# A change to a kernel

A Trainium2 kernel in raw Bass. Each change is traced through the code before it is run; then its result is given, and at the end why.

## The inputs

From the reference program:

~~~python
kernel_name = 'mk_macaron_d1_jaxref_r8_966a44'
_drawn_inputs = setup_inputs
def setup_inputs(seed: int=0):
    np.random.seed(seed)
    _w = jnp.asarray
    def _L0_attn_setup():
        import jax, jax.numpy as jnp
        import numpy as np
        HIDDEN = 256
        KEY_DIM = 256
        NUM_HEADS = 16
        EPS = 1e-05
        def rms_norm(x, w, eps=EPS):
            ms = jnp.mean(x * x, axis=-1, keepdims=True)
            return x * jax.lax.rsqrt(ms + eps) * w
        key = jax.random.key(seed)
        ks = jax.random.split(key, 6)
        bound = 1.0 / np.sqrt(HIDDEN)
        x = jax.random.normal(ks[0], (2, 256, HIDDEN), dtype=jnp.float32)
        rms_w = jnp.ones((HIDDEN,), dtype=jnp.float32)
        Wq = jax.random.uniform(ks[1], (HIDDEN, KEY_DIM), jnp.float32, -bound, bound)
        Wk = jax.random.uniform(ks[2], (HIDDEN, KEY_DIM), jnp.float32, -bound, bound)
        Wv = jax.random.uniform(ks[3], (HIDDEN, KEY_DIM), jnp.float32, -bound, bound)
        Wo = jax.random.uniform(ks[4], (KEY_DIM, HIDDEN), jnp.float32, -bound, bound)
        return {'x': x, 'rms_w': rms_w, 'Wq': Wq, 'Wk': Wk, 'Wv': Wv, 'Wo': Wo}
    _L0_attn_in = _L0_attn_setup()
    def _L0_ffn_setup():
        import jax, jax.numpy as jnp
        import numpy as np
        B, S, D, FF, E = (4, 256, 256, 1024, 2)
        key = jax.random.key(seed)
        k0, k1, k2, k3, k4 = jax.random.split(key, 5)
        s = 0.02
        return {'hidden_states': jax.random.normal(k0, (B, S, D), jnp.float32), 'gate_w': jax.random.normal(k1, (E, D), jnp.float32) * s, 'w_gate': jax.random.normal(k2, (E, FF, D), jnp.float32) * s, 'w_up': jax.random.normal(k3, (E, FF, D), jnp.float32) * s, 'w_down': jax.random.normal(k4, (E, D, FF), jnp.float32) * s}
    _L0_ffn_in = _L0_ffn_setup()
    _d = {'L0_attn_x': _L0_attn_in['x'], 'L0_attn_rms_w': _L0_attn_in['rms_w'], 'L0_attn_Wq': _L0_attn_in['Wq'], 'L0_attn_Wk': _L0_attn_in['Wk'], 'L0_attn_Wv': _L0_attn_in['Wv'], 'L0_attn_Wo': _L0_attn_in['Wo'], 'L0_ffn_gate_w': _L0_ffn_in['gate_w'], 'L0_ffn_w_gate': _L0_ffn_in['w_gate'], 'L0_ffn_w_up': _L0_ffn_in['w_up'], 'L0_ffn_w_down': _L0_ffn_in['w_down']}
    _x0 = _d['L0_attn_x']
    _d['L0_attn_x'] = jax.random.normal(jax.random.fold_in(jax.random.key(seed), 1), (8, 512, 256), dtype=_x0.dtype)
    del _x0
    return _d
def setup_inputs(seed=0):
    import zlib
    import numpy as np
    out = dict(_drawn_inputs(seed))
    spreads = {'L0_attn_rms_w': (1.0, 0.6)}
    factors = {'L0_attn_Wq': 8.0,
     'L0_attn_Wk': 8.0,
     'L0_attn_Wv': 2.836,
     'L0_attn_Wo': 2.777,
     'L0_ffn_gate_w': 5.196,
     'L0_ffn_w_gate': 3.817,
     'L0_ffn_w_up': 3.774,
     'L0_ffn_w_down': 3.773}
    for name, (base, spread) in spreads.items():
        noise = np.random.default_rng([zlib.crc32(name.encode()), seed]).standard_normal(out[name].shape)
        drawn = base * np.exp(spread * noise) if base else spread * noise
        out[name] = jnp.asarray(drawn.astype(out[name].dtype))
    for name, factor in factors.items():
        out[name] = (out[name] * factor).astype(out[name].dtype)
    return out
~~~

## The kernel

This version passes the check below. Parts that the changes do not touch are left out, as marked.

~~~python
from contextlib import ExitStack
import concourse.bass as bass
from concourse import mybir
F32 = mybir.dt.float32
F32R = mybir.dt.float32r
BF16 = mybir.dt.bfloat16
F16 = mybir.dt.float16
ALU = mybir.AluOpType
ACT = mybir.ActivationFunctionType
P = 128
B, S, D = 8, 512, 256
E, FF = 2, 1024
H = 16
HD = D // H
T = S // P
KB = D // P
FB = FF // P
UNITS = E * FB
EPS = 1e-5
QSCALE = -1.0 / 16.0
HUGE = 3e38
TWO_ONES = 1.0 + 0x3F80 / 2**23
QPART = [0, 1, 2, 0, 1, 0]
KPART = [0, 0, 0, 1, 1, 2]
ROWS = HD * len(QPART)
VW = 3 * HD + 1
FILLS = 3 * H
GROUPS = 2
HG = H // GROUPS
PER_SLOT = 5
WQ, WK, WV, WO = 0, D, 2 * D, 3 * D
PIECES = 3 * E + 1
STAGES = 4
S_FILLS = [[(3, 0)], [(2, 0), (0, 384)], [(1, 0)]]
ST_FILLS = [[(0, 0)], [(1, 0), (3, 384)], [(2, 0)]]
ST_WIDTH = [512, 512, 256]
DVE_LINKS = {"start": 8, "A0": 0, "A": 28, "B0": 14, "B": 14, "B7": 6}
POOL_LINKS = {"start": 5, "A0": 0, "A": 1, "B0": 6, "B": 6, "B7": 5}
def half_a(k, ffn, attend):
    extra = [[] for _ in range(UNITS)]
    fills = []
    if attend:
        for f in range(FILLS + 2):
            now = []
            if f < FILLS:
                now += [("scores_t", f), ("exp", f), ("causal", f)]
            if 1 <= f <= FILLS:
                now += [("p_split", f - 1)]
            if f >= 2:
                now += [("pv", f - 2)]
                if (f - 2) % (3 * HG) == 3 * HG - 1:
                    now += [("o_norm", (f - 2) // (3 * HG))]
            fills.append(now)
        extra[12] += [("transpose", "o")]
        extra[13] += [("out_proj", 0), ("out_proj", 1), ("stats", "second"), ("norm", "second")]
        extra[14] += [("transpose", "second"), ("route_a", "second")]
        extra[15] += [("route_b", "second")]
    if ffn and isinstance(k, int) and k == 0:
        for n, s in ((2, 0), (3, 2), (4, 3), (5, 5), (6, 6)):
            extra[s] += [("weights", n)]
    return steps("A", k, ffn, extra, fills, 1)
def half_b(k, ffn, project, ahead):
    extra = [[] for _ in range(UNITS)]
    fills = []
    if project:
        extra[0] += [("stats", "attn"), ("norm", "attn")]
        extra[1] += [("transpose", "attn")]
        extra[2] += [("proj", 0), ("proj", 1), ("proj_rest", 0), ("proj_rest", 1), ("qk_in", 0)]
        extra[3] += [("proj", 2), ("proj", 3), ("proj_rest", 2), ("proj_rest", 3), ("qk_in", 1)]
        extra[4] += [("proj", 4), ("proj", 5), ("proj_rest", 4), ("proj_rest", 5)]
        fills = [[("scores", f)] for f in range(FILLS)]
        if ahead:
            extra[8] += [("stats", "first"), ("norm", "first")]
            extra[9] += [("transpose", "first"), ("route_a", "first")]
            extra[10] += [("route_b", "first")]
        extra[15] += [("row_max", 0)]
    return steps("B", k, ffn, extra, fills, 5)
def steps(half, k, ffn, extra, fills, first):
    out = []
    fills = list(fills)
    pending = not (isinstance(k, int) and (half, k) in (("A", 0), ("A", 1), ("B", B)))
    for s in range(UNITS):
        def fill():
            if s >= first and fills:
                out.extend(fills.pop(0))
        down = s > 0 and ffn or s == 0 and pending
        for kb in range(KB):
            if ffn:
                out.append(("gate", s, kb))
            if kb == 0:
                fill()
        for kb in range(KB):
            if ffn:
                out.append(("up", s, kb))
            fill()
        for i in range(T):
            if down:
                out.append(("down", s - 1, i))
            if i % 2:
                fill()
        if down and s in (0, FB):
            out.append(("x_update", s - 1))
        out.extend(extra[s])
        if ffn:
            out.append(("h_split", s))
    while fills:
        out.extend(fills.pop(0))
    return out
class Round:
    def __init__(self, k):
        self.k = k
        self.fixed = isinstance(k, int)
        self.first = self.fixed and k == 0
        self.last = self.fixed and k == B
    def unit(self, half):
        if half == "A":
            return 0 if self.first else 32 * self.k - 16
        return 240 if self.last else 16 if self.first else 32 * self.k
    def batch(self, half):
        return self.k - 1 if half == "A" else self.k
    def transposed(self, what):
        if what == "first":
            return 2 if self.first else 4 * self.k + 2
        if what == "attn":
            return 1 if self.first else 4 * self.k + 1
        short = 1 if self.last else 0
        return 4 * self.k - 1 - short if what == "o" else 4 * self.k - short
    def normed(self, what):
        if what == "first":
            return 2 if self.first else 3 * self.k + 2
        if what == "attn":
            return 1 if self.first else 3 * self.k + 1
        return 3 * self.k - (1 if self.last else 0)
    def routed(self, what):
        if what == "first":
            return 1 if self.first else 2 * self.k + 1
        return 2 * self.k - (1 if self.last else 0)
class Start(Round):
    def __init__(self):
        Round.__init__(self, 0)
    def transposed(self, what):
        return 0
    def normed(self, what):
        return 0
    def routed(self, what):
        return 0
class Links:
    def __init__(self, eng, sem, per_part):
        self.eng, self.sem, self.per = eng, sem, per_part
        self.base, self.n, self.part = 0, 0, "start"
# ... lines 151 to 157 left out
        before = p["start"]
# ... lines 159 to 167 left out
def macaron(nc, x, rms_w, gate_w, w_gate, w_up, w_down, w_attn, out):
    with ExitStack() as ctx:
        def sb(name, shape, dt):
            return ctx.enter_context(nc.sbuf_tensor(name, shape, dt))
        def sem(name):
            return ctx.enter_context(nc.semaphore(name))
# ... lines 174 to 182 left out
        x_b = sb("x_b", [P, T, D], F32)
        x_c = sb("x_c", [P, T, D], F32)
# ... lines 185 to 191 left out
        qt = sb("qt", [P, H, S], BF16)
        kt = sb("kt", [P, H, S], BF16)
        v_parts = sb("v_parts", [P, T, H, VW], BF16)
        p_words, split_words, o_words = 2 * S, 3 * S, T * HG * VW
        area = sb("area", [P, p_words + split_words + o_words], F32)
        p_f32 = area[:, 0:p_words].rearrange("p (r n) -> p r n", r=2)
        p_f16 = area[:, p_words:p_words + split_words].bitcast(F16)
        p_hi = p_f16[:, 0:3 * S].rearrange("p (r n) -> p r n", r=3)
        p_lo = p_f16[:, 3 * S:6 * S].rearrange("p (r n) -> p r n", r=3)
        o_raw = area[:, p_words + split_words:].rearrange("p (i h c) -> p i h c", i=T, h=HG)
        xn = area[:, 0:T * D].rearrange("p (i d) -> p i d", i=T)
        rest = area[:, 0:2 * S].rearrange("p (r n) -> p r n", r=2)
        qk_parts = area[:, 2 * S:2 * S + 6 * S].bitcast(BF16).rearrange("p (c r n) -> p c r n", c=4, r=3)
        ident = sb("ident", [P, P], F32)
        mask = sb("mask", [P, S], BF16)
        w_diff = sb("w_diff", [P, 2, D], F32)
        rms_col = sb("rms_col", [P, KB], F32)
        minus_half = sb("minus_half", [P, T], F32)
        bn6 = sb("bn6", [P, T, 6], F32)
        mean_var = sb("mean_var", [P, T, 2], F32)
        rstd = sb("rstd", [P, T], F32)
        rms_scale = sb("rms_scale", [P, T], F32)
        tmp_pool = sb("tmp_pool", [P, T], F32)
        dlogit = sb("dlogit", [P, T], F32)
        neg_abs = sb("neg_abs", [P, T], F32)
        e_abs = sb("e_abs", [P, T], F32)
        prob = sb("prob", [P, T], F32)
        coef_a = sb("coef_a", [P, E, T], F32)
        coef_b = sb("coef_b", [P, E, T], F32)
        row_min = sb("row_min", [P, P], F32)
        max_parts = sb("max_parts", [P, 3, P], BF16)
        junk = w_diff[:, 1, :]
        recip = sb("recip", [P, T, HG], F32)
        ps_g = ctx.enter_context(nc.psum_tensor("ps_g", [P, S], F32))
        ps_u = ctx.enter_context(nc.psum_tensor("ps_u", [P, S], F32))
        ps_y = ctx.enter_context(nc.psum_tensor("ps_y", [P, T, D], F32))
        ps_t = ctx.enter_context(nc.psum_tensor("ps_t", [P, KB, S], F32))
        ps_r = ctx.enter_context(nc.psum_tensor("ps_r", [P, 2, S], F32))
        ps_o = ps_t[:, 1, 0:T * VW]
        ps_m = ps_t[:, 0, 0:P]
        qk_scratch = nc.dram_tensor("qk_scratch", [4, 3, HG, HD, S], BF16, kind="Internal").ap()
        max_scratch = nc.dram_tensor("max_scratch", [3, T, H, P], BF16, kind="Internal").ap()
        w_in = [sem(f"w_in{n}") for n in range(PIECES)]
        small_in, x_in, x_out = sem("small_in"), sem("x_in"), sem("x_out")
        qk_saved, max_saved, max_in = sem("qk_saved"), sem("max_saved"), sem("max_in")
        qk_loaded = [sem(f"qk_loaded{g}") for g in range(GROUPS)]
        const_ready, ones_ready, diff_ready = sem("const_ready"), sem("ones_ready"), sem("diff_ready")
        w_hi_done, w_ready = sem("w_hi_done"), sem("w_ready")
        stats_done, rstd_done, xn_ready = sem("stats_done"), sem("rstd_done"), sem("xn_ready")
# ... lines 241 to 246 left out
        proj_done, part1_done, rest_done, part2_done, part3_done = (
            sem("proj_done"), sem("part1_done"), sem("rest_done"), sem("part2_done"), sem("part3_done"))
# ... lines 249 to 251 left out
        p_hi_done, p_lo_done, pv_done = sem("p_hi_done"), sem("p_lo_done"), sem("pv_done")
        o_copied, o_normed, wo_done, x_c_ready = sem("o_copied"), sem("o_normed"), sem("wo_done"), sem("x_c_ready")
# ... lines 254 to 262 left out
        def flat(ap):
            return ap.rearrange("p a b -> p (a b)")
        def xt_of(what):
            return (xt_a_hi, xt_a_lo) if what in ("first", "attn") else (xt_b_hi, xt_b_lo)
        def source(what):
            return {"first": x_a, "attn": x_b, "second": x_c}[what]
        def diag(ap):
            return ap.rearrange("p (a b) -> p a b", b=P)[:, 0:4:3, :]
# ... lines 271 to 303 left out
        def met(eng):
            eng.sem_inc(met_waits[eng], 1)
        def down_unit(half, r, s):
            base = r.unit("B") if half == "end" else r.unit(half)
            return base + s, s % UNITS
        @block.sync
        def _(sp):
            def batch_view(ap, n):
                return ap[bass.ds(n, 1)].rearrange("o (i p) d -> p (o i) d", p=P)
            sp.dma_start(x_a[:], batch_view(x, 0)).then_inc(x_in, 16)
            sp.dma_start(w_diff[:], gate_w.partition_broadcast(P)).then_inc(small_in, 16)
            sp.dma_start(rms_col[:], rms_w).then_inc(small_in, 16)
            for n in range(PIECES):
                if n >= STAGES:
                    sp.wait_ge(w_ready, n - STAGES + 1)
                sp.dma_start(stage[n % STAGES], flat(raw[n])).then_inc(w_in[n], 16)
            def emit(half, r, st):
                a = r.batch(half) if half != "end" else None
                if st[0] == "x_update":
                    u, s = down_unit(half, r, st[1])
                    if s != UNITS - 1:
                        return
                    if half == "B":
                        if not (r.last or r.fixed and r.k == B - 1):
                            sp.wait_ge(x_updated, 2 * pass_of(r, "A") + 2)
                            met(sp)
                            sp.dma_start(x_a[:], batch_view(x, r.k + 1)).then_inc(x_in, 16)
                    else:
                        done = 15 if half == "end" else None
                        n = B - 1 if half == "end" else r.k - 2
                        if half == "end":
                            sp.wait_ge(x_updated, 2 * (done + 1))
                        else:
                            sp.wait_ge(x_updated, 2 * (2 * r.k - 2) + 2)
                            met(sp)
                        sp.dma_start(batch_view(out, n), x_c[:]).then_inc(x_out, 16)
                elif st[0] == "proj_rest" and st[1] < 4:
                    c = st[1]
                    sp.wait_ge(part3_done, 6 * a + c + 1)
                    sp.dma_start(qk_scratch[c].rearrange("r h d t -> (h d) r t"),
                                 qk_parts[:, c]).then_inc(qk_saved, 16)
                elif st[0] == "qk_in":
                    g = st[1]
                    sp.wait_ge(qk_saved, 16 * (4 * a + 2 * g + 2))
                    met(sp)
                    if g == 0:
                        if r.first:
                            sp.wait_ge(w_ready, PIECES)
                        else:
                            sp.wait_ge(st_done, FILLS * a)
                    for n in range(len(QPART)):
                        rows = slice(HD * n, HD * n + HD)
                        heads = slice(HG * g, HG * g + HG)
                        sp.dma_start(qt[rows, heads, :], qk_scratch[2 * g, QPART[n]].rearrange(
                            "h d t -> d h t")).then_inc(qk_loaded[g], 16)
                        sp.dma_start(kt[rows, heads, :], qk_scratch[2 * g + 1, KPART[n]].rearrange(
                            "h d t -> d h t")).then_inc(qk_loaded[g], 16)
                elif st[0] == "row_max":
                    sp.wait_ge(max_parts_done, a + 1)
                    sp.dma_start(max_scratch.rearrange("r i h s -> (i h) r s"),
                                 max_parts[0:T * H]).then_inc(max_saved, 16)
                    sp.wait_ge(max_saved, 16 * (a + 1))
                    for n in range(3):
                        sp.dma_start(qt[ROWS + n:ROWS + n + 1].rearrange("o h (i s) -> o h i s", i=T),
                                     max_scratch[n:n + 1].rearrange("o i h s -> o h i s")
                                     ).then_inc(max_in, 16)
# ... lines 370 to 372 left out
        def _(pool):
            link = Links(pool, pool_link, POOL_LINKS)
            link(pool.memset(ident[:], 0.0))
            link(pool.affine_select(out=ident[:], in_=ident[:], compare_op=ALU.not_equal, fill=1.0,
                                    base=0, pattern=[[-1, P]], channel_multiplier=1))
            link(pool.memset(mask[:], 0.0))
            link(pool.affine_select(out=mask[:, S - P:S], in_=mask[:, S - P:S], compare_op=ALU.is_ge,
                                    fill=HUGE, base=0, pattern=[[-1, P]], channel_multiplier=1))
            pool.memset(minus_half[:], -0.5)
            pool.memset(v_parts[:], 1.0)
            pool.memset(row_min[:], 0.0).then_inc(const_ready, 1)
            pool.wait_ge(const_ready, 1)
            def emit(half, r, st):
                if st[0] == "stats":
                    n = r.normed(st[1])
                    pool.wait_ge(stats_done, n + 1)
                    met(pool)
                    var = mean_var[:, :, 1]
                    link(pool.tensor_scalar(tmp_pool[:], var, EPS, None, ALU.add))
                    ins = pool.tensor_tensor(rstd[:], tmp_pool[:], minus_half[:], ALU.pow)
                    if st[1] == "attn":
                        link(ins)
                        link(pool.tensor_tensor(tmp_pool[:], rstd[:], rstd[:], ALU.mult))
                        link(pool.tensor_tensor(tmp_pool[:], tmp_pool[:], var, ALU.mult))
                        met(pool)
                        link(pool.tensor_scalar(tmp_pool[:], tmp_pool[:], EPS, None, ALU.add))
                        ins = pool.tensor_tensor(rms_scale[:], tmp_pool[:], minus_half[:], ALU.pow)
                    ins.then_inc(rstd_done, 1)
                elif st[0] == "weights" and st[1] == PIECES - 1:
                    pool.wait_ge(w_ready, PIECES)
                    pool.wait_ge(h_lo_done, 12)
                    pool.memset(kt[ROWS:ROWS + 3].bitcast(F32), TWO_ONES).then_inc(ones_ready, 1)
                    pool.wait_ge(ones_ready, 1)
                elif st[0] == "h_split":
                    u = r.unit(half) + st[1]
                    pool.wait_ge(h_hi_done, u + 1)
                    for c in (slice(0, S // 2), slice(S // 2, S)):
                        pool.tensor_tensor(h_lo[:, c], hid[:, st[1] % 2, c], h_hi[:, c].bitcast(F32),
                                           ALU.subtract).then_inc(h_lo_done, 1)
                elif st[0] == "causal":
                    f = st[1]
                    pool.wait_ge(exp_done, FILLS * r.batch(half) + f + 1)
                    met(pool)
                    p = p_f32[:, f % 2, :]
                    p = diag(p) if f % 3 == 1 else p[:, 0:P]
                    pool.affine_select(out=p, in_=p, compare_op=ALU.is_ge, fill=0.0, base=0,
                                       pattern=[[0, 2], [1, P]] if f % 3 == 1 else [[1, P]],
                                       channel_multiplier=-1).then_inc(causal_done, 1)
            for st in start_stages:
                emit("start", Start(), st)
            run(pool, emit, link.enter)
        @block.scalar
        def _(act):
            def emit(half, r, st):
                what = st[0]
                if what == "weights":
                    n = st[1]
                    act.wait_ge(w_in[n], 16)
                    act.activation(flat(split[n][0]), stage[n % STAGES], ACT.Copy).then_inc(w_hi_done, 1)
                elif what == "transpose":
                    n = r.transposed(st[1])
                    if half == "start" or r.first and st[1] == "attn":
                        act.wait_ge(small_in, 32)
                    for kb in range(KB):
                        act.wait_ge(t_done, 2 * n + kb + 1)
                        scale = rms_col[:, kb:kb + 1] if st[1] == "attn" else 1.0
                        act.activation(xt_of(st[1])[0][:, kb, :], ps_t[:, kb, :], ACT.Copy,
# ... lines 440 to 464 left out
                elif what == "proj_rest":
# ... lines 466 to 469 left out
                    else:
                        act.activation(v_parts[:, 2 * (c - 4):2 * (c - 4) + 2, :, HD:2 * HD],
                                       rest[:, c % 2, :].rearrange("p (i h d) -> p i h d", i=2, h=H),
                                       ACT.Copy).then_inc(part2_done, 1)
                elif what == "exp":
                    a, f = r.batch(half), st[1]
                    act.wait_ge(st_done, FILLS * a + f + 1)
                    if f >= 2 or not (r.fixed and r.k == 1):
                        act.wait_ge(p_lo_done, FILLS * a + f - 1)
                    n = ST_WIDTH[f % 3]
                    act.activation(p_f32[:, f % 2, 0:n], ps_r[:, f % 2, 0:n], ACT.Exp,
                                   scale=-1.0).then_inc(exp_done, 1)
                elif what == "p_split" and st[1] % 3:
                    a, f = r.batch(half), st[1]
                    act.wait_ge(causal_done, FILLS * a + f + 1)
                    if f >= 3 or not (r.fixed and r.k == 1):
                        act.wait_ge(pv_done, FILLS * a + f - 2)
                    n = ST_WIDTH[f % 3]
                    act.activation(p_hi[:, f % 3, 0:n], p_f32[:, f % 2, 0:n], ACT.Copy).then_inc(p_hi_done, 1)
                elif what == "pv" and st[1] % 3 == 2:
                    a, h = r.batch(half), st[1] // 3
                    act.wait_ge(pv_done, FILLS * a + 3 * h + 3)
                    if h % HG == 0:
                        act.wait_ge(o_normed, 2 * a + h // HG)
                    act.activation(o_raw[:, :, h % HG, :], ps_o.rearrange("p (i c) -> p i c", i=T),
                                   ACT.Copy).then_inc(o_copied, 1)
            for st in start_stages:
                emit("start", Start(), st)
            run(act, emit)
        @block.vector
        def _(dve):
            link = Links(dve, dve_link, DVE_LINKS)
            dve.wait_ge(small_in, 32)
            dve.tensor_tensor(w_diff[:, 0, :], w_diff[:, 0, :], w_diff[:, 1, :],
                              ALU.subtract).then_inc(diff_ready, 1)
            dve.wait_ge(diff_ready, 1)
            def emit(half, r, st):
                what = st[0]
# ... lines 508 to 512 left out
                elif what == "stats":
# ... lines 514 to 524 left out
                    for i in range(T):
                        ins = dve.bn_aggr(mean_var[:, i, :], bn6[:, i, :])
                    ins.then_inc(stats_done, 1)
                elif what == "norm":
                    src = source(st[1])
                    dve.wait_ge(stats_done, r.normed(st[1]) + 1)
                    dve.wait_ge(rstd_done, r.normed(st[1]) + 1)
                    if st[1] == "second":
                        dve.wait_ge(p_lo_done, FILLS * (r.batch(half) + 1))
                    elif st[1] == "first" and half == "B":
                        dve.wait_ge(part3_done, 6 * r.batch(half) + 6)
                    for i in range(T):
                        ins = dve.tensor_scalar(xn[:, i, :], src[:, i, :], mean_var[:, i, 0:1],
                                                rstd[:, i:i + 1], ALU.subtract, ALU.mult)
                    if st[1] == "attn":
                        link(ins)
                        link(dve.tensor_tensor(flat(x_b[:]), flat(x_b[:]), flat(xn), ALU.add))
                        for i in range(T):
                            ins = dve.tensor_scalar(xn[:, i, :], xn[:, i, :], rms_scale[:, i:i + 1], None,
                                                    ALU.mult)
                    ins.then_inc(xn_ready, 1)
                elif what == "transpose":
                    n = r.transposed(st[1])
                    hi, lo = xt_of(st[1])
# ... lines 549 to 558 left out
                elif what == "route_a":
                    dve.wait_ge(xn_ready, r.normed(st[1]) + 1)
                    for i in range(T):
                        link(dve.tensor_tensor_reduce(junk, xn[:, i, :], w_diff[:, 0, :], 1.0, 0.0,
                                                      ALU.mult, ALU.add, dlogit[:, i:i + 1]))
                    dve.scalar_tensor_tensor(out=neg_abs[:], in0=dlogit[:], scalar=-1.0, in1=dlogit[:],
                                             op0=ALU.mult, op1=ALU.min).then_inc(dlogit_done, 1)
                elif what == "route_b":
                    coef = coef_a if st[1] == "first" else coef_b
# ... lines 568 to 642 left out
                elif what == "row_max":
                    a = r.batch(half)
                    m = ps_m[0:T * H]
                    parts, left = max_parts[0:T * H], w_diff[0:T * H, 1, 0:P]
                    dve.wait_ge(mt_done, a + 1)
                    link(dve.tensor_scalar(parts[:, 0, :], m, -1.0, None, ALU.mult))
                    link(dve.scalar_tensor_tensor(out=left, in0=m, scalar=-1.0, in1=parts[:, 0, :],
# ... lines 650 to 653 left out
                elif what == "p_split":
                    a, f = r.batch(half), st[1]
                    n = ST_WIDTH[f % 3]
                    if f % 3:
                        dve.wait_ge(p_hi_done, 2 * H * a + 2 * (f // 3) + f % 3)
                    else:
                        dve.wait_ge(causal_done, FILLS * a + f + 1)
                        if f or not (r.fixed and r.k == 1):
                            dve.wait_ge(pv_done, FILLS * a + f - 2)
                        link(dve.tensor_copy(p_hi[:, 0, 0:n], p_f32[:, f % 2, 0:n]))
                    dve.tensor_tensor(p_lo[:, f % 3, 0:n], p_f32[:, f % 2, 0:n], p_hi[:, f % 3, 0:n],
                                      ALU.subtract).then_inc(p_lo_done, 1)
                elif what == "o_norm":
                    a, g = r.batch(half), st[1]
                    dve.wait_ge(o_copied, H * a + HG * (g + 1))
                    if g == 0 and not (r.fixed and r.k == 1):
                        dve.wait_ge(x_out, 16 * a)
                    o = x_c[:, :, HD * HG * g:HD * HG * (g + 1)].rearrange("p i (h d) -> p i h d", h=HG)
                    dve.tensor_tensor(o, o_raw[:, :, :, 0:HD], o_raw[:, :, :, HD:2 * HD], ALU.add)
                    link(dve.reciprocal(recip[:], o_raw[:, :, :, 3 * HD]))
                    link(dve.tensor_tensor(o, o, o_raw[:, :, :, 2 * HD:3 * HD], ALU.add))
                    dve.tensor_tensor(o, o, recip[:].unsqueeze(3).to_broadcast([P, T, HG, HD]),
                                      ALU.mult).then_inc(o_normed, 1)
                elif what == "out_proj":
                    a, g = r.batch(half), st[1]
# ... lines 679 to 691 left out
        def _(pe):
# ... lines 693 to 700 left out
            def emit(half, r, st):
                what = st[0]
                if what == "transpose":
                    n = r.transposed(st[1])
                    if st[1] == "o":
                        pe.wait_ge(o_normed, 2 * r.batch(half) + 2)
                        src = x_c
                    else:
                        pe.wait_ge(xn_ready, r.normed(st[1]) + 1)
                        src = xn
                    if half == "start":
# ... lines 712 to 819 left out
                elif what == "pv":
# ... lines 821 to 827 left out
                    for j, at in ST_FILLS[f % 3]:
                        for i in range(j, T):
                            for p in (p_hi, p_lo):
                                ins = pe.matmul(ps_o[:, i * VW:(i + 1) * VW],
                                                p[:, f % 3, at + (i - j) * P:at + (i - j + 1) * P],
                                                v_parts[:, j, h, :],
                                                start=(f % 3 == 0 and i == 0 and p is p_hi),
                                                stop=(f % 3 == 2), skip_group_check=True)
                    ins.then_inc(pv_done, 1)
                elif what == "out_proj":
                    a, g = r.batch(half), st[1]
# ... lines 839 to 852 left out
def kernel(L0_attn_x, L0_attn_rms_w, L0_attn_Wq, L0_attn_Wk, L0_attn_Wv, L0_attn_Wo, L0_ffn_gate_w,
# ... lines 854 to 861 left out
    attn = np.concatenate([np.asarray(w) for w in (L0_attn_Wq, L0_attn_Wk, L0_attn_Wv, L0_attn_Wo)], axis=1)
# ... lines 863 to 872 left out
    args = [nc.dram_tensor(n, a.shape, mybir.dt.from_np(a.dtype), kind="ExternalInput").ap()
            for n, a in arrays.items()]
    args.append(nc.dram_tensor("out", (B, S, D), F32, kind="ExternalOutput").ap())
# ... lines 876 to 879 left out
~~~

## The check

Each version is built for the chip and then run in the instruction-level simulator with its race detector on. The run must end, and the outputs must be finite and agree with the reference within bounds. A version can fail by a data race, a semaphore race, a deadlock, NaN or inf, wrong values, a read of memory that it has not written, or a refusal by the build. The simulator fills memory that was never written with NaN and refuses most reads of bytes that still belong to an earlier tile.

## Change 1, to the kernel above

~~~diff
--- before.py
+++ after.py
@@ -27,84 +27,93 @@
 FILLS = 3 * H
 GROUPS = 2
 HG = H // GROUPS
-PER_SLOT = 5
+OG = 4
 WQ, WK, WV, WO = 0, D, 2 * D, 3 * D
 PIECES = 3 * E + 1
 STAGES = 4
 S_FILLS = [[(3, 0)], [(2, 0), (0, 384)], [(1, 0)]]
 ST_FILLS = [[(0, 0)], [(1, 0), (3, 384)], [(2, 0)]]
 ST_WIDTH = [512, 512, 256]
-DVE_LINKS = {"start": 8, "A0": 0, "A": 28, "B0": 14, "B": 14, "B7": 6}
-POOL_LINKS = {"start": 5, "A0": 0, "A": 1, "B0": 6, "B": 6, "B7": 5}
+DVE_LINKS = {"start": 8, "A0": 0, "A": 32, "B0": 13, "B": 13, "B7": 5}
+POOL_LINKS = {"start": 7, "A0": 0, "A": 3, "B0": 13, "B": 13, "B7": 10}
 def half_a(k, ffn, attend):
-    extra = [[] for _ in range(UNITS)]
-    fills = []
+    plan = {}
     if attend:
-        for f in range(FILLS + 2):
+        fills = []
+        for f in range(FILLS + 3):
             now = []
             if f < FILLS:
                 now += [("scores_t", f), ("exp", f), ("causal", f)]
-            if 1 <= f <= FILLS:
-                now += [("p_split", f - 1)]
-            if f >= 2:
-                now += [("pv", f - 2)]
-                if (f - 2) % (3 * HG) == 3 * HG - 1:
-                    now += [("o_norm", (f - 2) // (3 * HG))]
+            if 2 <= f < FILLS + 2:
+                now += [("p_split", f - 2)]
+            if f >= 3:
+                now += [("pv", f - 3)]
+                if (f - 3) % (3 * OG) == 3 * OG - 1:
+                    now += [("o_norm", (f - 3) // (3 * OG))]
             fills.append(now)
-        extra[12] += [("transpose", "o")]
-        extra[13] += [("out_proj", 0), ("out_proj", 1), ("stats", "second"), ("norm", "second")]
-        extra[14] += [("transpose", "second"), ("route_a", "second")]
-        extra[15] += [("route_b", "second")]
+        place(plan, A_SCORES, fills)
+        put(plan, (12, 3), ("transpose", "o"))
+        put(plan, (12, 4), ("out_proj", 0), ("out_proj", 1), ("stats", "second"))
+        put(plan, (13, 4), ("norm", "second"))
+        put(plan, (14, 2), ("transpose", "second"), ("route_a", "second"))
+        put(plan, (15, 2), ("route_b", "second"))
     if ffn and isinstance(k, int) and k == 0:
         for n, s in ((2, 0), (3, 2), (4, 3), (5, 5), (6, 6)):
-            extra[s] += [("weights", n)]
-    return steps("A", k, ffn, extra, fills, 1)
+            put(plan, (s, 4), ("weights", n))
+    return steps("A", k, ffn, plan)
 def half_b(k, ffn, project, ahead):
-    extra = [[] for _ in range(UNITS)]
-    fills = []
+    plan = {}
     if project:
-        extra[0] += [("stats", "attn"), ("norm", "attn")]
-        extra[1] += [("transpose", "attn")]
-        extra[2] += [("proj", 0), ("proj", 1), ("proj_rest", 0), ("proj_rest", 1), ("qk_in", 0)]
-        extra[3] += [("proj", 2), ("proj", 3), ("proj_rest", 2), ("proj_rest", 3), ("qk_in", 1)]
-        extra[4] += [("proj", 4), ("proj", 5), ("proj_rest", 4), ("proj_rest", 5)]
-        fills = [[("scores", f)] for f in range(FILLS)]
+        put(plan, (0, 4), ("stats", "attn"))
+        put(plan, (1, 2), ("norm", "attn"))
+        put(plan, (1, 4), ("transpose", "attn"))
+        proj = [[] for _ in range(8)]
+        for c in range(6):
+            proj[c].append(("proj", c))
+            proj[c + 1].append(("proj_rest", c))
+        proj[3].append(("qk_in", 0))
+        proj[5].append(("qk_in", 1))
+        place(plan, B_PROJ, proj)
         if ahead:
-            extra[8] += [("stats", "first"), ("norm", "first")]
-            extra[9] += [("transpose", "first"), ("route_a", "first")]
-            extra[10] += [("route_b", "first")]
-        extra[15] += [("row_max", 0)]
-    return steps("B", k, ffn, extra, fills, 5)
-def steps(half, k, ffn, extra, fills, first):
+            put(plan, (3, 0), ("stats", "first"))
+            put(plan, (4, 1), ("norm", "first"))
+            put(plan, (4, 4), ("transpose", "first"), ("route_a", "first"))
+            put(plan, (5, 1), ("route_b", "first"))
+        place(plan, B_SCORES, [[("scores", f)] for f in range(FILLS)])
+        put(plan, (15, 4), ("row_max", 0))
+    return steps("B", k, ffn, plan)
+A_SCORES, B_PROJ, B_SCORES = (1, 0), (2, 0), (5, 1)
+POINTS = 5
+def put(plan, where, *stages):
+    plan.setdefault(where, []).extend(stages)
+def place(plan, start, groups):
+    at = start[0] * POINTS + start[1]
+    for n, group in enumerate(groups):
+        where = min(at + n, UNITS * POINTS - 1)
+        put(plan, (where // POINTS, where % POINTS), *group)
+def steps(half, k, ffn, plan):
     out = []
-    fills = list(fills)
     pending = not (isinstance(k, int) and (half, k) in (("A", 0), ("A", 1), ("B", B)))
     for s in range(UNITS):
-        def fill():
-            if s >= first and fills:
-                out.extend(fills.pop(0))
-        down = s > 0 and ffn or s == 0 and pending
+        down = ffn if s else pending
         for kb in range(KB):
             if ffn:
                 out.append(("gate", s, kb))
             if kb == 0:
-                fill()
+                out.extend(plan.get((s, 0), []))
         for kb in range(KB):
             if ffn:
                 out.append(("up", s, kb))
-            fill()
+            out.extend(plan.get((s, 1 + kb), []))
         for i in range(T):
             if down:
                 out.append(("down", s - 1, i))
             if i % 2:
-                fill()
-        if down and s in (0, FB):
-            out.append(("x_update", s - 1))
-        out.extend(extra[s])
+                if down and i == T - 1 and s in (0, FB):
+                    out.append(("x_update", s - 1))
+                out.extend(plan.get((s, 3 + i // 2), []))
         if ffn:
             out.append(("h_split", s))
-    while fills:
-        out.extend(fills.pop(0))
     return out
 class Round:
     def __init__(self, k):
@@ -192,25 +201,31 @@
         qt = sb("qt", [P, H, S], BF16)
         kt = sb("kt", [P, H, S], BF16)
         v_parts = sb("v_parts", [P, T, H, VW], BF16)
-        p_words, split_words, o_words = 2 * S, 3 * S, T * HG * VW
+        p_words, split_words, o_words = 3 * S, 4 * S, T * OG * VW
         area = sb("area", [P, p_words + split_words + o_words], F32)
-        p_f32 = area[:, 0:p_words].rearrange("p (r n) -> p r n", r=2)
+        p_f32 = area[:, 0:p_words].rearrange("p (r n) -> p r n", r=3)
         p_f16 = area[:, p_words:p_words + split_words].bitcast(F16)
-        p_hi = p_f16[:, 0:3 * S].rearrange("p (r n) -> p r n", r=3)
-        p_lo = p_f16[:, 3 * S:6 * S].rearrange("p (r n) -> p r n", r=3)
-        o_raw = area[:, p_words + split_words:].rearrange("p (i h c) -> p i h c", i=T, h=HG)
+        p_hi = p_f16[:, 0:4 * S].rearrange("p (r n) -> p r n", r=4)
+        p_lo = p_f16[:, 4 * S:8 * S].rearrange("p (r n) -> p r n", r=4)
+        o_raw = area[:, p_words + split_words:].rearrange("p (i h c) -> p i h c", i=T, h=OG)
         xn = area[:, 0:T * D].rearrange("p (i d) -> p i d", i=T)
         rest = area[:, 0:2 * S].rearrange("p (r n) -> p r n", r=2)
+        max_parts = area[:, 0:3 * P // 2].bitcast(BF16).rearrange("p (r n) -> p r n", r=3)
+        max_rest = area[:, 2 * P:3 * P]
         qk_parts = area[:, 2 * S:2 * S + 6 * S].bitcast(BF16).rearrange("p (c r n) -> p c r n", c=4, r=3)
         ident = sb("ident", [P, P], F32)
         mask = sb("mask", [P, S], BF16)
-        w_diff = sb("w_diff", [P, 2, D], F32)
+        w_diff = sb("w_diff", [P, D], F32)
         rms_col = sb("rms_col", [P, KB], F32)
         minus_half = sb("minus_half", [P, T], F32)
         bn6 = sb("bn6", [P, T, 6], F32)
         mean_var = sb("mean_var", [P, T, 2], F32)
         rstd = sb("rstd", [P, T], F32)
+        shift = sb("shift", [P, T], F32)
         rms_scale = sb("rms_scale", [P, T], F32)
+        attn_scale = sb("attn_scale", [P, T], F32)
+        attn_shift = sb("attn_shift", [P, T], F32)
+        res_scale = sb("res_scale", [P, T], F32)
         tmp_pool = sb("tmp_pool", [P, T], F32)
         dlogit = sb("dlogit", [P, T], F32)
         neg_abs = sb("neg_abs", [P, T], F32)
@@ -219,9 +234,8 @@
         coef_a = sb("coef_a", [P, E, T], F32)
         coef_b = sb("coef_b", [P, E, T], F32)
         row_min = sb("row_min", [P, P], F32)
-        max_parts = sb("max_parts", [P, 3, P], BF16)
-        junk = w_diff[:, 1, :]
-        recip = sb("recip", [P, T, HG], F32)
+        junk = sb("junk", [P, D], BF16)
+        recip = sb("recip", [P, T, OG], F32)
         ps_g = ctx.enter_context(nc.psum_tensor("ps_g", [P, S], F32))
         ps_u = ctx.enter_context(nc.psum_tensor("ps_u", [P, S], F32))
         ps_y = ctx.enter_context(nc.psum_tensor("ps_y", [P, T, D], F32))
@@ -233,7 +247,8 @@
         max_scratch = nc.dram_tensor("max_scratch", [3, T, H, P], BF16, kind="Internal").ap()
         w_in = [sem(f"w_in{n}") for n in range(PIECES)]
         small_in, x_in, x_out = sem("small_in"), sem("x_in"), sem("x_out")
-        qk_saved, max_saved, max_in = sem("qk_saved"), sem("max_saved"), sem("max_in")
+        max_saved, max_in = sem("max_saved"), sem("max_in")
+        qk_saved = [sem(f"qk_saved{g}") for g in range(GROUPS)]
         qk_loaded = [sem(f"qk_loaded{g}") for g in range(GROUPS)]
         const_ready, ones_ready, diff_ready = sem("const_ready"), sem("ones_ready"), sem("diff_ready")
         w_hi_done, w_ready = sem("w_hi_done"), sem("w_ready")
@@ -311,7 +326,7 @@
             def batch_view(ap, n):
                 return ap[bass.ds(n, 1)].rearrange("o (i p) d -> p (o i) d", p=P)
             sp.dma_start(x_a[:], batch_view(x, 0)).then_inc(x_in, 16)
-            sp.dma_start(w_diff[:], gate_w.partition_broadcast(P)).then_inc(small_in, 16)
+            sp.dma_start(x_c[:, 0:E, :], gate_w.partition_broadcast(P)).then_inc(small_in, 16)
             sp.dma_start(rms_col[:], rms_w).then_inc(small_in, 16)
             for n in range(PIECES):
                 if n >= STAGES:
@@ -341,10 +356,10 @@
                     c = st[1]
                     sp.wait_ge(part3_done, 6 * a + c + 1)
                     sp.dma_start(qk_scratch[c].rearrange("r h d t -> (h d) r t"),
-                                 qk_parts[:, c]).then_inc(qk_saved, 16)
+                                 qk_parts[:, c]).then_inc(qk_saved[c // 2], 16)
                 elif st[0] == "qk_in":
                     g = st[1]
-                    sp.wait_ge(qk_saved, 16 * (4 * a + 2 * g + 2))
+                    sp.wait_ge(qk_saved[g], 32 * (a + 1))
                     met(sp)
                     if g == 0:
                         if r.first:
@@ -389,14 +404,21 @@
                     met(pool)
                     var = mean_var[:, :, 1]
                     link(pool.tensor_scalar(tmp_pool[:], var, EPS, None, ALU.add))
-                    ins = pool.tensor_tensor(rstd[:], tmp_pool[:], minus_half[:], ALU.pow)
+                    link(pool.tensor_tensor(rstd[:], tmp_pool[:], minus_half[:], ALU.pow))
+                    met(pool)
+                    link(pool.tensor_scalar(tmp_pool[:], mean_var[:, :, 0], -1.0, None, ALU.mult))
+                    ins = pool.tensor_tensor(shift[:], tmp_pool[:], rstd[:], ALU.mult)
                     if st[1] == "attn":
                         link(ins)
                         link(pool.tensor_tensor(tmp_pool[:], rstd[:], rstd[:], ALU.mult))
                         link(pool.tensor_tensor(tmp_pool[:], tmp_pool[:], var, ALU.mult))
                         met(pool)
                         link(pool.tensor_scalar(tmp_pool[:], tmp_pool[:], EPS, None, ALU.add))
-                        ins = pool.tensor_tensor(rms_scale[:], tmp_pool[:], minus_half[:], ALU.pow)
+                        link(pool.tensor_tensor(rms_scale[:], tmp_pool[:], minus_half[:], ALU.pow))
+                        link(pool.tensor_tensor(attn_scale[:], rstd[:], rms_scale[:], ALU.mult))
+                        link(pool.tensor_tensor(attn_shift[:], shift[:], rms_scale[:], ALU.mult))
+                        met(pool)
+                        ins = pool.tensor_scalar(res_scale[:], rstd[:], 1.0, None, ALU.add)
                     ins.then_inc(rstd_done, 1)
                 elif st[0] == "weights" and st[1] == PIECES - 1:
                     pool.wait_ge(w_ready, PIECES)
@@ -413,7 +435,7 @@
                     f = st[1]
                     pool.wait_ge(exp_done, FILLS * r.batch(half) + f + 1)
                     met(pool)
-                    p = p_f32[:, f % 2, :]
+                    p = p_f32[:, f % 3, :]
                     p = diag(p) if f % 3 == 1 else p[:, 0:P]
                     pool.affine_select(out=p, in_=p, compare_op=ALU.is_ge, fill=0.0, base=0,
                                        pattern=[[0, 2], [1, P]] if f % 3 == 1 else [[1, P]],
@@ -429,6 +451,18 @@
                     n = st[1]
                     act.wait_ge(w_in[n], 16)
                     act.activation(flat(split[n][0]), stage[n % STAGES], ACT.Copy).then_inc(w_hi_done, 1)
+                elif what == "norm":
+                    n = r.normed(st[1])
+                    act.wait_ge(rstd_done, n + 1)
+                    if st[1] == "second":
+                        act.wait_ge(p_lo_done, FILLS * (r.batch(half) + 1))
+                    elif st[1] == "first" and half == "B":
+                        act.wait_ge(part3_done, 6 * r.batch(half) + 6)
+                    scale, bias = (attn_scale, attn_shift) if st[1] == "attn" else (rstd, shift)
+                    for i in range(T):
+                        ins = act.activation(xn[:, i, :], source(st[1])[:, i, :], ACT.Identity,
+                                             bias=bias[:, i:i + 1], scale=scale[:, i:i + 1])
+                    ins.then_inc(xn_ready, 1)
                 elif what == "transpose":
                     n = r.transposed(st[1])
                     if half == "start" or r.first and st[1] == "attn":
@@ -474,24 +508,24 @@
                 elif what == "exp":
                     a, f = r.batch(half), st[1]
                     act.wait_ge(st_done, FILLS * a + f + 1)
-                    if f >= 2 or not (r.fixed and r.k == 1):
-                        act.wait_ge(p_lo_done, FILLS * a + f - 1)
+                    if f >= 3 or not (r.fixed and r.k == 1):
+                        act.wait_ge(p_lo_done, FILLS * a + f - 2)
                     n = ST_WIDTH[f % 3]
-                    act.activation(p_f32[:, f % 2, 0:n], ps_r[:, f % 2, 0:n], ACT.Exp,
+                    act.activation(p_f32[:, f % 3, 0:n], ps_r[:, f % 2, 0:n], ACT.Exp,
                                    scale=-1.0).then_inc(exp_done, 1)
                 elif what == "p_split" and st[1] % 3:
                     a, f = r.batch(half), st[1]
                     act.wait_ge(causal_done, FILLS * a + f + 1)
-                    if f >= 3 or not (r.fixed and r.k == 1):
-                        act.wait_ge(pv_done, FILLS * a + f - 2)
+                    if f >= 4 or not (r.fixed and r.k == 1):
+                        act.wait_ge(pv_done, FILLS * a + f - 3)
                     n = ST_WIDTH[f % 3]
-                    act.activation(p_hi[:, f % 3, 0:n], p_f32[:, f % 2, 0:n], ACT.Copy).then_inc(p_hi_done, 1)
+                    act.activation(p_hi[:, f % 4, 0:n], p_f32[:, f % 3, 0:n], ACT.Copy).then_inc(p_hi_done, 1)
                 elif what == "pv" and st[1] % 3 == 2:
                     a, h = r.batch(half), st[1] // 3
                     act.wait_ge(pv_done, FILLS * a + 3 * h + 3)
-                    if h % HG == 0:
-                        act.wait_ge(o_normed, 2 * a + h // HG)
-                    act.activation(o_raw[:, :, h % HG, :], ps_o.rearrange("p (i c) -> p i c", i=T),
+                    if h % OG == 0:
+                        act.wait_ge(o_normed, H // OG * a + h // OG)
+                    act.activation(o_raw[:, :, h % OG, :], ps_o.rearrange("p (i c) -> p i c", i=T),
                                    ACT.Copy).then_inc(o_copied, 1)
             for st in start_stages:
                 emit("start", Start(), st)
@@ -500,8 +534,7 @@
         def _(dve):
             link = Links(dve, dve_link, DVE_LINKS)
             dve.wait_ge(small_in, 32)
-            dve.tensor_tensor(w_diff[:, 0, :], w_diff[:, 0, :], w_diff[:, 1, :],
-                              ALU.subtract).then_inc(diff_ready, 1)
+            dve.tensor_tensor(w_diff[:], x_c[:, 0, :], x_c[:, 1, :], ALU.subtract).then_inc(diff_ready, 1)
             dve.wait_ge(diff_ready, 1)
             def emit(half, r, st):
                 what = st[0]
@@ -525,24 +558,12 @@
                     for i in range(T):
                         ins = dve.bn_aggr(mean_var[:, i, :], bn6[:, i, :])
                     ins.then_inc(stats_done, 1)
-                elif what == "norm":
-                    src = source(st[1])
-                    dve.wait_ge(stats_done, r.normed(st[1]) + 1)
-                    dve.wait_ge(rstd_done, r.normed(st[1]) + 1)
-                    if st[1] == "second":
-                        dve.wait_ge(p_lo_done, FILLS * (r.batch(half) + 1))
-                    elif st[1] == "first" and half == "B":
-                        dve.wait_ge(part3_done, 6 * r.batch(half) + 6)
+                elif what == "norm" and st[1] == "attn":
+                    dve.wait_ge(xn_ready, r.normed(st[1]) + 1)
                     for i in range(T):
-                        ins = dve.tensor_scalar(xn[:, i, :], src[:, i, :], mean_var[:, i, 0:1],
-                                                rstd[:, i:i + 1], ALU.subtract, ALU.mult)
-                    if st[1] == "attn":
-                        link(ins)
-                        link(dve.tensor_tensor(flat(x_b[:]), flat(x_b[:]), flat(xn), ALU.add))
-                        for i in range(T):
-                            ins = dve.tensor_scalar(xn[:, i, :], xn[:, i, :], rms_scale[:, i:i + 1], None,
-                                                    ALU.mult)
-                    ins.then_inc(xn_ready, 1)
+                        ins = dve.tensor_scalar(x_b[:, i, :], x_b[:, i, :], res_scale[:, i:i + 1],
+                                                shift[:, i:i + 1], ALU.mult, ALU.add)
+                    link(ins)
                 elif what == "transpose":
                     n = r.transposed(st[1])
                     hi, lo = xt_of(st[1])
@@ -559,7 +580,7 @@
                 elif what == "route_a":
                     dve.wait_ge(xn_ready, r.normed(st[1]) + 1)
                     for i in range(T):
-                        link(dve.tensor_tensor_reduce(junk, xn[:, i, :], w_diff[:, 0, :], 1.0, 0.0,
+                        link(dve.tensor_tensor_reduce(junk[:], xn[:, i, :], w_diff[:], 1.0, 0.0,
                                                       ALU.mult, ALU.add, dlogit[:, i:i + 1]))
                     dve.scalar_tensor_tensor(out=neg_abs[:], in0=dlogit[:], scalar=-1.0, in1=dlogit[:],
                                              op0=ALU.mult, op1=ALU.min).then_inc(dlogit_done, 1)
@@ -643,7 +664,7 @@
                 elif what == "row_max":
                     a = r.batch(half)
                     m = ps_m[0:T * H]
-                    parts, left = max_parts[0:T * H], w_diff[0:T * H, 1, 0:P]
+                    parts, left = max_parts[0:T * H], max_rest[0:T * H]
                     dve.wait_ge(mt_done, a + 1)
                     link(dve.tensor_scalar(parts[:, 0, :], m, -1.0, None, ALU.mult))
                     link(dve.scalar_tensor_tensor(out=left, in0=m, scalar=-1.0, in1=parts[:, 0, :],
@@ -658,21 +679,21 @@
                         dve.wait_ge(p_hi_done, 2 * H * a + 2 * (f // 3) + f % 3)
                     else:
                         dve.wait_ge(causal_done, FILLS * a + f + 1)
-                        if f or not (r.fixed and r.k == 1):
-                            dve.wait_ge(pv_done, FILLS * a + f - 2)
-                        link(dve.tensor_copy(p_hi[:, 0, 0:n], p_f32[:, f % 2, 0:n]))
-                    dve.tensor_tensor(p_lo[:, f % 3, 0:n], p_f32[:, f % 2, 0:n], p_hi[:, f % 3, 0:n],
+                        if f >= 4 or not (r.fixed and r.k == 1):
+                            dve.wait_ge(pv_done, FILLS * a + f - 3)
+                        link(dve.tensor_copy(p_hi[:, f % 4, 0:n], p_f32[:, f % 3, 0:n]))
+                    dve.tensor_tensor(p_lo[:, f % 4, 0:n], p_f32[:, f % 3, 0:n], p_hi[:, f % 4, 0:n],
                                       ALU.subtract).then_inc(p_lo_done, 1)
                 elif what == "o_norm":
                     a, g = r.batch(half), st[1]
-                    dve.wait_ge(o_copied, H * a + HG * (g + 1))
+                    dve.wait_ge(o_copied, H * a + OG * (g + 1))
                     if g == 0 and not (r.fixed and r.k == 1):
                         dve.wait_ge(x_out, 16 * a)
-                    o = x_c[:, :, HD * HG * g:HD * HG * (g + 1)].rearrange("p i (h d) -> p i h d", h=HG)
+                    o = x_c[:, :, HD * OG * g:HD * OG * (g + 1)].rearrange("p i (h d) -> p i h d", h=OG)
                     dve.tensor_tensor(o, o_raw[:, :, :, 0:HD], o_raw[:, :, :, HD:2 * HD], ALU.add)
                     link(dve.reciprocal(recip[:], o_raw[:, :, :, 3 * HD]))
                     link(dve.tensor_tensor(o, o, o_raw[:, :, :, 2 * HD:3 * HD], ALU.add))
-                    dve.tensor_tensor(o, o, recip[:].unsqueeze(3).to_broadcast([P, T, HG, HD]),
+                    dve.tensor_tensor(o, o, recip[:].unsqueeze(3).to_broadcast([P, T, OG, HD]),
                                       ALU.mult).then_inc(o_normed, 1)
                 elif what == "out_proj":
                     a, g = r.batch(half), st[1]
@@ -703,7 +724,7 @@
                 if what == "transpose":
                     n = r.transposed(st[1])
                     if st[1] == "o":
-                        pe.wait_ge(o_normed, 2 * r.batch(half) + 2)
+                        pe.wait_ge(o_normed, H // OG * (r.batch(half) + 1))
                         src = x_c
                     else:
                         pe.wait_ge(xn_ready, r.normed(st[1]) + 1)
@@ -829,7 +850,7 @@
                         for i in range(j, T):
                             for p in (p_hi, p_lo):
                                 ins = pe.matmul(ps_o[:, i * VW:(i + 1) * VW],
-                                                p[:, f % 3, at + (i - j) * P:at + (i - j + 1) * P],
+                                                p[:, f % 4, at + (i - j) * P:at + (i - j + 1) * P],
                                                 v_parts[:, j, h, :],
                                                 start=(f % 3 == 0 and i == 0 and p is p_hi),
                                                 stop=(f % 3 == 2), skip_group_check=True)
~~~

### Trace

1. Hunks in order.
 - `PER_SLOT` becomes `OG = 4`, and the link tables change.
 - `half_a`, `half_b` and `steps` use a `plan` of points (s,0..4). `p_split` lags by 2 and `pv` by 3.
 - `area` is re-cut: `p_f32` 3 slots, `p_hi`/`p_lo` 4 slots, `o_raw` 4 heads. `max_parts` and `max_rest` move into `area`. `w_diff` shrinks and `junk` becomes BF16. New: `shift`, `attn_scale`, `attn_shift`, `res_scale`.
 - `qk_saved` becomes two semaphores.
 - The gate load goes to `x_c[:, 0:E, :]`.
 - Pool stats gain shift and scale operations.
 - `norm` moves to ScalarE, and VectorE keeps only the `x_b` update.
 - exp, p_split, pv and o_norm take new moduli and wait values.

2. Link counts. Pool start: 4 constant links, plus 3 in plain stats (add, pow, negate), gives 7. "A": 3. Attn stats: 3, then `link(ins)`, two mults, one add, then pow, attn_scale and attn_shift, gives 10. With "first", 13; B7 has 10. VectorE "A": o_norm has 2 links per group, so going from 2 groups to 4 adds 4 and 28 becomes 32. "B" norm drops from 2 links to 1: 14 to 13, 6 to 5. Every table entry agrees. The bodies of `enter` and `__call__` are left out.

3. Schedule.
 - A: 51 groups from point 5 end at point 55, (11,0), before transpose "o" at (12,3).
 - B: projection groups 0..7 occupy (2,0)..(3,2). proj 5 is at (3,0) and proj_rest 5 at (3,1), ahead of norm "first" at (4,1).
 - Scores take points 26..73, (5,1)..(14,3), ahead of row_max at (15,4), so nothing is clamped.
 - x_update keeps its place after down 3: `if down and i == T - 1 and s in (0, FB)` sits before point (s,4), where stats attn stands.
 - Transpose order stays attn, first, o, second, so the `transposed` numbers hold.
 - weights 6 at (6,4) follows h_split 0..5, so `h_lo_done` 12 can be met.

4. Shapes. `area` is 1536 + 2048 + 4·4·49 = 4368 words. `p_f16` spans words 1536..3584, which is 4096 F16 and equals 8·S. `qk_parts` spans 1024..4096, inside. `max_parts` is words 0..192, giving 384 BF16 = 3·128; `max_rest` is 256..384, disjoint from it. `recip` [P,4,4] matches `o_raw[:, :, :, 3 * HD]`. SBUF use shrinks slightly: area +960 bytes, w_diff −1024, max_parts −768, junk +512.

5. Does exp overwrite a `p_f32` slot still in use? exp f reuses the slot of f−3, and `act.wait_ge(p_lo_done, FILLS * a + f - 2)` is the completion of p_split f−3. For f=3, a=0 it waits 1. For f=20 it waits 18, meaning 0..17 are done. For f=47 it waits 45. The low part reads `p_f32` last, after the high part and after causal, so the slot is free.

6. Does a split overwrite an F16 slot still being multiplied? Slot f%4 was last used by f−4. Both engines wait `pv_done, FILLS * a + f - 3`, which is pv f−4 complete. In round 1, f=0..3 skip the wait and touch slots 0..3 for the first time. At f%3≠0, VectorE's `p_lo` write follows `p_hi_done`, whose ScalarE producer held the pv wait. pv f reads slot f%4 over the widths written (512, 512, 256). Closed.

7. Deadlock inside group f? ScalarE does exp f, high split f−2, then copy for pv f−3. exp f needs p_lo of f−3, emitted in group f−1. Split f−2 needs causal f−2, also earlier. pv f−3 needs p_lo of f−3, earlier. `o_raw`: h=4 waits `o_normed` 4a+1. o_norm 0 follows pv 11 (h=3) and waits `o_copied` 16a+4, which ScalarE issues just before. h=12 waits 4a+3, produced after h=11. Transpose "o" waits 4(a+1), four increments per batch. No cycle in the printed waits. The lines that guard `ps_r` and `ps_o` on TensorE are left out; their per-fill counts are unchanged.

8. Are the new scale operands ready and protected? Pool's rstd, shift, rms_scale, attn_scale and attn_shift are each linked or are the last instruction carrying `rstd_done`. ScalarE waits `rstd_done, n + 1`. VectorE reads `res_scale` and `shift` after `xn_ready`, which ScalarE posts after that wait. Overwrite: the next Pool stats waits `stats_done`, posted by VectorE after it has passed `xn_ready` in norm attn or in route_a, so ScalarE's reads are over. `mean_var` is rewritten only after VectorE has passed the same chain.

9. Is the arithmetic the same? shift = −mean·rstd, so Identity gives x·rstd + shift = xn. For attn both terms carry rms_scale. `x_b` becomes x_b(1 + rstd) + shift = x_b + xn. The Trainium skill says ACTIVATE computes func(scale·in + bias) with per-partition operands in fp32, and lists identity among the filler functions of every set, so the operands are legal and precision holds. The in-place `x_b` update waits `xn_ready`, after ScalarE's reads.

10. `xn` aliases `p_f32` slots 0 and 1, `rest`, and now `max_parts`.
 - norm second waits `p_lo_done` 48(a+1): all p_f32 readers done.
 - norm first in B waits `part3_done` 6a+6.
 - norm attn waits rstd, behind stats, behind VectorE's route_a. TensorE's read of the older xn is covered by ScalarE's `t_done` waits in its transposes.
 - row_max writes `max_parts` over xn after route_a on VectorE. TensorE's transpose read of xn precedes mt in TensorE program order, and VectorE waits `mt_done`. The skill says matmuls complete in program order.

11. After row_max: is `max_parts` overwritten while its DMA reads? SP waits `max_saved` before the `max_in` loads. The wait of scores_t on `max_in` is in left-out lines, but it is the only source of the max rows that feed exp. exp waits `st_done`. Under the name `max_rest`, its 128 words are used by VectorE only.

12. `qk_parts` against the enlarged area: p_f32 slot 2 (1024..1536) lies on chunk 0. Its save finishes before `sp.wait_ge(qk_saved[0], 32)` lets the loads go, and scores and scores_t follow the loads. `o_raw` at 3584 overlaps chunk 3, saved under `qk_saved[1]`. SP order is save 0, 1, 2, qk_in 0, save 3, qk_in 1. Each semaphore gets exactly two increments of 16 per batch and is waited at their full sum, so unlike the old shared count, save 2 cannot stand in for save 0 or 1.

13. proj c now follows proj_rest c−1. Slot c%2 of `rest` and `ps_r` is reused at c+2, one group after proj_rest c was issued, so a wait on c−2 can be met. Those wait lines are left out; the order of c per semaphore is unchanged.

14. Gate rows in `x_c`: VectorE reads them after `small_in` 32, and the next writer is VectorE's o_norm in round 1. In A, o_norm 0 now comes at group 14, (3,4). SP's output DMA from `x_c` is issued at s=0 and o_norm holds `x_out` 16a; with k=2, a=1 that is 16, one output. Closed. `junk` in BF16 is discarded and the accumulator goes to fp32 `dlogit`. A left-out use of `junk` or `qk_saved` cannot be checked.

15. Weighing: every printed count and alias closes. The riskiest new access is ScalarE writing `xn` over shared `area`, closed by `act.wait_ge(p_lo_done, FILLS * (r.batch(half) + 1))` and `act.wait_ge(part3_done, 6 * r.batch(half) + 6)`. What remains is the left-out projection and TensorE waits. The forecast is a pass.

Verdict before the run: it passes the check (chance of passing: 84 in 100).

### Result

The version passed the check.

## Why change 1 passed

A near version failed with a semaphore race:

~~~text
SemaphoreRace: SP (I-75) waits for semaphore $110 qk_saved >= 32, which can be met by SP (I-69) (incremented it to 16), SP (I-71) (incremented it to 32) and also by SP (I-71) (incremented it to 32), SP (I-73) (incremented it to 48): on hardware the wait may pass after either.
~~~

From that version to this one:

~~~diff
--- before.py
+++ after.py
@@ -248,5 +248,6 @@
         w_in = [sem(f"w_in{n}") for n in range(PIECES)]
         small_in, x_in, x_out = sem("small_in"), sem("x_in"), sem("x_out")
-        qk_saved, max_saved, max_in = sem("qk_saved"), sem("max_saved"), sem("max_in")
+        max_saved, max_in = sem("max_saved"), sem("max_in")
+        qk_saved = [sem(f"qk_saved{g}") for g in range(GROUPS)]
         qk_loaded = [sem(f"qk_loaded{g}") for g in range(GROUPS)]
         const_ready, ones_ready, diff_ready = sem("const_ready"), sem("ones_ready"), sem("diff_ready")
@@ -356,8 +357,8 @@
                     sp.wait_ge(part3_done, 6 * a + c + 1)
                     sp.dma_start(qk_scratch[c].rearrange("r h d t -> (h d) r t"),
-                                 qk_parts[:, c]).then_inc(qk_saved, 16)
+                                 qk_parts[:, c]).then_inc(qk_saved[c // 2], 16)
                 elif st[0] == "qk_in":
                     g = st[1]
-                    sp.wait_ge(qk_saved, 16 * (4 * a + 2 * g + 2))
+                    sp.wait_ge(qk_saved[g], 32 * (a + 1))
                     met(sp)
                     if g == 0:
~~~

The place most likely to break was the count behind `qk_in`. The new plan puts `proj[3].append(("qk_in", 0))` after `proj_rest` 2, so three saves of `qk_parts` are issued before the first wait. In the near version all saves raised one `qk_saved`, and the wait was for 32. The message names it: SP (I-75) can be met by I-69 and I-71, or by I-71 and I-73 reaching 48. The third save could thus stand in for part of an earlier one, and the loads for group 0 could read `qk_scratch` before it had landed.

The passing version counts `qk_saved[c // 2]` and waits `sp.wait_ge(qk_saved[g], 32 * (a + 1))`. Chunks 0 and 1 give exactly 32 per batch on semaphore 0, chunks 2 and 3 on semaphore 1, so only the full set meets each wait. The deciding rule comes from the message; the Trainium skill's DMA page says the same of two DMAs in flight sharing one semaphore. The kernel before the change kept the shared count safe by order: `qk_in` 0 stood right after `proj_rest` 0 and 1, before saves 2 and 3 were issued.

On a chip. No chip run of this version is shown, and a pass in the simulator leaves that open.

The trace in hindsight. The forecast was right. Step 12 decided it: SP order save 0, 1, 2, qk_in 0, save 3, qk_in 1, with two increments of 16 per semaphore and batch. Its words "unlike the old shared count, save 2 cannot stand in for save 0 or 1" fit the near version; in the kernel before the change save 2 came after the wait. Step 4 lists area +960 bytes, w_diff −1024, max_parts −768 and junk +512, which sum to −320 per partition. It leaves out shift, attn_scale, attn_shift and res_scale, which add 64, and recip, which falls by 64, so −320 stands and "SBUF use shrinks slightly" holds. Steps 2, 7, 11, 13 and 14 leaned on left-out lines; the pass settles their doubts for the simulator only.

To carry over. When a reordering of stages lets a further DMA be issued before a wait on a shared completion semaphore, list the increments in flight at that wait and check that only the intended full set can reach its value.
